# A change to a kernel

A Trainium2 kernel in raw Bass. Each change is traced through the code before it is run; then its result is given, and at the end why.

## The inputs

The reference program's inputs, by name, type and shape:

~~~text
x: float32 [4, 256, 128]
ctx_512: float32 [4, 256, 64]
L0_attn_in_w_cls: float32 [384, 128]
L0_attn_in_b_cls: float32 [384]
L0_attn_out_w_cls: float32 [128, 128]
L0_attn_out_b_cls: float32 [128]
L0_attn_in_w_loc: float32 [384, 128]
L0_attn_in_b_loc: float32 [384]
L0_attn_out_w_loc: float32 [128, 128]
L0_attn_out_b_loc: float32 [128]
L0_xattn_Wk: float32 [128, 128]
L0_xattn_bk: float32 [128]
L0_xattn_Wq: float32 [128, 128]
L0_xattn_bq: float32 [128]
L0_xattn_Wv: float32 [128, 128]
L0_xattn_bv: float32 [128]
L0_xattn_Wck: float32 [64, 128]
L0_xattn_bck: float32 [128]
L0_xattn_Wcq: float32 [128, 128]
L0_xattn_bcq: float32 [128]
L0_xattn_Wcv: float32 [64, 128]
L0_xattn_bcv: float32 [128]
L0_xattn_Wp: float32 [128, 128]
L0_xattn_bp: float32 [128]
L0_ffn_norm_weight: float32 [128]
L0_ffn_router_weight: float32 [16, 128]
L0_ffn_router_bias: float32 [16]
L0_ffn_fc1_weight: float32 [16, 512, 128]
L0_ffn_fc1_bias: float32 [16, 512]
L0_ffn_fc2_weight: float32 [16, 128, 512]
L0_ffn_fc2_bias: float32 [16, 128]
L1_attn_w_ln_z: float32 [128, 128]
L1_attn_b_ln_z: float32 [128]
L1_attn_w_dt: float32 [128, 128]
L1_attn_b_dt: float32 [128]
L1_attn_w_y: float32 [128, 128]
L1_attn_b_y: float32 [128]
L1_attn_w_yact: float32 [128, 128]
L1_attn_b_yact: float32 [128]
L1_attn_h0: float32 [128]
L1_attn_w_fc: float32 [512, 128]
L1_attn_b_fc: float32 [512]
L1_attn_w_fcact: float32 [512, 128]
L1_attn_b_fcact: float32 [512]
L1_attn_w_out: float32 [128, 512]
L1_attn_b_out: float32 [128]
L1_attn_g_sio: float32 [128]
L1_attn_g_ffn: float32 [128]
L1_xattn_Wq: float32 [128, 128]
L1_xattn_bq: float32 [128]
L1_xattn_Wk: float32 [64, 128]
L1_xattn_bk: float32 [128]
L1_xattn_Wv: float32 [64, 128]
L1_xattn_bv: float32 [128]
L1_xattn_Wo: float32 [128, 128]
L1_xattn_bo: float32 [128]
L1_ffn_Wr: float32 [128, 8]
L1_ffn_W1: float32 [8, 128, 192]
L1_ffn_W2: float32 [8, 192, 128]
L1_ffn_W3: float32 [8, 128, 192]
~~~

## The kernel

This version passes the check below. Parts that the changes do not touch are left out, as marked.

~~~python
import concourse.bass as bass
from concourse import mybir
from collections import namedtuple
from contextlib import ExitStack
F32 = mybir.dt.float32
BF16 = mybir.dt.bfloat16
U32 = mybir.dt.uint32
ALU = mybir.AluOpType
ACT = mybir.ActivationFunctionType
AX = mybir.AxisListType
BATCH, SEQ, D = 4, 256, 128
CTX_D = 64
# ... lines 13 to 15 left out
TILES = BATCH * SEQ // P
# ... lines 17 to 30 left out
W128 = ["cls_q", "cls_k", "cls_v", "cls_o", "loc_q", "loc_k", "loc_v", "loc_o",
        "self_q", "self_k", "self_v", "cross_q", "self_o", "lnz", "dt", "wy", "yact", "enc_q", "enc_o"]
W64 = ["cross_k", "cross_v", "enc_k", "enc_v"]
COLS = ["loc_q", "loc_k", "self_q", "self_k", "cross_q", "cross_k", "enc_q", "enc_k", "cls_q", "cls_k",
        "lnz", "dt", "wy", "yact", "h0", "g_sio", "g_ffn", "fc0", "fc1", "fc2", "fc3",
# ... lines 36 to 59 left out
class Job:
    def __init__(self, kind, b, name, qT, kvT, rows, w, cols, vrow, out=None, first=None):
        self.kind, self.b, self.name = kind, b, name
        self.qT, self.kvT, self.rows = qT, kvT, rows
        self.w, self.cols, self.vrow = w, cols, vrow
# ... lines 65 to 69 left out
def memory(nc, ctx):
# ... lines 71 to 80 left out
    m.bank = [ctx.enter_context(nc.psum_tensor(f"bank{i}", [P, 512], F32)) for i in range(8)]
    m.w128 = sb("w128", [P, len(W128), D])
# ... lines 83 to 85 left out
    m.cols = sb("cols", [P, len(COLS)])
# ... lines 87 to 131 left out
def col(m, name):
    return m.cols[:, COLS.index(name):COLS.index(name) + 1]
# ... lines 134 to 137 left out
def w128(m, name):
    return m.w128[:, W128.index(name), :]
# ... lines 140 to 149 left out
def chain(engine, sem, count=None):
# ... lines 151 to 156 left out
class ClassToken:
    def __init__(self, nc, m, dram, ctx):
# ... lines 159 to 169 left out
        self.uses = [(slot, "cls", i) for i, slot in enumerate(S_CLS[2:])]
# ... lines 171 to 182 left out
    def sync(self, sp, slot):
        m, dram = self.m, self.dram
        if slot == 0:
            sp.dma_start(m.xT[0][:, :], dram["xT"]).then_inc(self.in_x, 16)
            sp.dma_start(m.w128[:, :, :], dram["w128"]).then_inc(self.in_w, 16)
            sp.dma_start(m.cols[:, HEAD_COLS:], dram["cols"][:, HEAD_COLS:]).then_inc(self.in_c, 16)
            by_head = dram["cols"].rearrange("(d g h) c -> g d h c", d=HD, g=2)
            for g in range(2):
                sp.dma_start(m.cols[P // 2 * g:P // 2 * (g + 1), 0:HEAD_COLS], by_head[g, :, :, 0:HEAD_COLS]).then_inc(self.in_c, 16)
# ... lines 192 to 259 left out
    def tensor(self, pe, slot):
        m, t, B = self.m, self.nc.tensor, self.m.bank
# ... lines 262 to 265 left out
        if slot == S_CLS[0]:
            t.matmul(B[3][:, 0:BATCH], w128(m, "cls_q"), m.xT[0][:, 0:TOK:SEQ], start=True, stop=True).then_inc(self.s_q, 1)
            for c in range(2):
                t.matmul(B[c][:, :], w128(m, "cls_k"), m.xT[0][:, 512 * c:512 * c + 512],
                         start=True, stop=True).then_inc(self.s_k, 1)
            for i in range(TILES):
                t.matmul(B[2 + 3 * (i // 4)][:, (i % 4) * D:(i % 4 + 1) * D], m.xT[0][:, i * P:(i + 1) * P],
                         w128(m, "cls_v"), start=True, stop=True).then_inc(self.s_v, 1)
# ... lines 274 to 296 left out
        if slot == S_CLS[4]:
            pe.wait_ge(self.m1_read, self.m1_no["cls", 2])
            pe.wait_ge(self.s_cxe, 1)
            for b in range(BATCH):
                ins = t.matmul(B[7][0:1, b * D:(b + 1) * D], self.cc[:, b:b + 1], w128(m, "cls_o"), start=True, stop=True)
            ins.then_inc(self.m1_full, 1)
    def scalar(self, act, slot):
        m, s, B = self.m, self.nc.scalar, self.m.bank
        link = chain(act, self.achain, self.act_count)
        if slot == 0:
            act.wait_ge(self.in_c, 48)
            link(s.mul(m.qs_cols[:, :], m.cols[:, :], SCALE))
# ... lines 309 to 321 left out
    def vector(self, dve, slot):
        m, v, B = self.m, self.nc.vector, self.m.bank
        link = chain(dve, m.dve_done, m.dve_count)
        if slot == 0:
# ... lines 326 to 328 left out
            for name in H128[0:2]:
                v.tensor_copy(half_dim_head(h128(m, name)), dim_half_head(w128(m, name))).then_inc(self.halves, 1)
        if slot == S_CLS[0] + 1:
            for name in H128[2:]:
                v.tensor_copy(half_dim_head(h128(m, name)), dim_half_head(w128(m, name))).then_inc(self.halves, 1)
# ... lines 334 to 384 left out
F_GATED = 8
# ... lines 386 to 415 left out
def keep_warm(nc, m, bank, times):
    for _ in range(times):
        nc.tensor.matmul(bank[:, :], m.identb[:, :], m.causal_qk[:, 0:4, :], start=True, stop=True)
# ... lines 419 to 432 left out
def attention_pipeline(nc, m, jobs, tag, max_banks, side=None, then=None, cleared=False, fill=16, dve_first=False, tight=False):
# ... lines 434 to 443 left out
    B = m.bank
# ... lines 445 to 449 left out
    out_no = {n: i for i, n in enumerate(outs)}
    masked = {FULL: [], CAUSAL: [(h, "pool") for h in range(HEADS)],
              LOCAL: [(h, ("pe", "pool", "pe", "dve")[h % 4]) for h in range(HEADS)]}
    def kept_by(engine, n, heads=HEADS):
# ... lines 454 to 456 left out
    scaled = [n for n in outs if jobs[n].out["xT"] is None]
# ... lines 458 to 463 left out
    m0_no = {(s, n): i for i, (_, s, n) in enumerate(m0)}
    m1_no = {(s, n): i for i, (_, s, n) in enumerate(m1)}
    with ctx:
# ... lines 467 to 503 left out
        def inside(slot, offset):
            for n, first in enumerate(start):
# ... lines 506 to 524 left out
        def _(sp):
            for slot in range(slots):
# ... lines 527 to 531 left out
                for step, (offset, _) in enumerate(S_STACK):
# ... lines 533 to 540 left out
        def _(pool):
# ... lines 542 to 593 left out
            for slot in range(slots):
# ... lines 595 to 601 left out
                for step, offset in enumerate(S_PARTS):
# ... lines 603 to 606 left out
                if n is not None and jobs[n].out:
                    i = out_no[n]
                    w = 2 * QT if n in scaled else QT
                    pool.wait_ge(var_ready, i + 1)
                    if n in scaled:
                        scaled_variance(nc, m.veps[:, QT:2 * QT], m.mv[:, 0:QT, 1], MOE_EPS).then_inc(veps_ready, 1)
                    g.tensor_scalar(m.veps[:, 0:QT], m.mv[:, 0:QT, 1], LN_EPS, None, ALU.add).then_inc(veps_ready, 1)
                    pool.wait_ge(veps_ready, i + 1 + sum(k <= n for k in scaled))
# ... lines 615 to 620 left out
        def _(pe):
            t = nc.tensor
            for slot in range(slots):
# ... lines 624 to 672 left out
                if n is not None:
                    pe.wait_ge(m0_read, m0_no["ott", n])
                    if steps[n] is not LAST:
                        keep_warm(nc, m, M0, F_OTT)
# ... lines 677 to 683 left out
                if n is not None and jobs[n].out:
                    pe.wait_ge(m0_read, m0_no["yt", n])
                    if steps[n] is not LAST:
                        keep_warm(nc, m, M0, F_YT)
# ... lines 688 to 695 left out
                if nm is not None:
# ... lines 697 to 700 left out
                    if r == 0:
                        if nm == 0:
                            pe.wait_ge(high_in, 1)
                        keep_warm(nc, m, MX[c % NMX], fill if nm == 0 else F_STACK)
                        pe.wait_ge(stack[nm % 4], 16 * TERMS * (nm // 4 + 1))
                    elif slot < S_HEAD:
                        keep_warm(nc, m, PV[0], F_FILL)
# ... lines 708 to 710 left out
                if nh is not None:
                    score_bank_free(pe, nh, h)
                    if h == 0:
                        keep_warm(nc, m, score_bank(nh, h), F_SHIFT)
# ... lines 715 to 775 left out
        def _(act):
            s = nc.scalar
            for slot in range(slots):
# ... lines 779 to 781 left out
                if n is not None:
# ... lines 783 to 786 left out
                    s.activation(m.qk32[n % 2][:, 0:SEQ], M0[:, 0:SEQ], ACT.Identity, bias=j.cols[0], scale=SCALE)
                    s.activation(m.qk32[n % 2][:, SEQ:2 * SEQ], M0[:, SEQ:2 * SEQ], ACT.Identity,
                                 bias=j.cols[1]).then_inc(m0_read, 1)
# ... lines 790 to 836 left out
        def _(dve):
# ... lines 838 to 856 left out
            for slot in range(slots):
# ... lines 858 to 917 left out
                if n is not None and jobs[n].out:
# ... lines 919 to 921 left out
                    if n in scaled:
# ... lines 923 to 952 left out
def layer0_attention(nc, m, dram):
    with ExitStack() as ctx:
# ... lines 955 to 958 left out
        for b in range(BATCH):
            j = Job(LOCAL, b, "local", m.xT[0], m.xT[0], P, (h128(m, "loc_q"), h128(m, "loc_k"), w128(m, "loc_v")),
                    (scol(m, "loc_q"), col(m, "loc_k")), row(m, "loc_v"),
                    out=dict(w=w128(m, "loc_o"), bias="loc_o", x=m.x[0], y=m.x[1], xT=m.xT[1], cls=True, wait=None))
            j.out_of = None
            jobs.append(j)
        for b in range(BATCH):
            j = Job(CAUSAL, b, "self", m.xT[1], m.xT[1], P, (h128(m, "self_q"), h128(m, "self_k"), w128(m, "self_v")),
# ... lines 967 to 969 left out
            j = Job(FULL, b, "cross", m.xT[1], m.ctxT, CTX_D, (h128(m, "cross_q"), h64(m, "cross_k"), w64(m, "cross_v")),
                    (scol(m, "cross_q"), col(m, "cross_k")), row(m, "cross_v"), first=True,
                    out=dict(w=w128(m, "self_o"), bias="self_o", x=m.x[1], y=m.x[2], xT=None, cls=False, wait=b + 1))
# ... lines 973 to 976 left out
def layer1_cross(nc, m, router, last_norm, top2):
    jobs = []
    for b in range(BATCH):
        j = Job(FULL, b, "enc", m.xT[1], m.ctxT, CTX_D, (h128(m, "enc_q"), h64(m, "enc_k"), w64(m, "enc_v")),
                (scol(m, "enc_q"), col(m, "enc_k")), row(m, "enc_v"),
                out=dict(w=w128(m, "enc_o"), bias="enc_o", x=m.x[1], y=m.x[2], xT=m.xT[0], cls=False, wait=None))
# ... lines 983 to 986 left out
def expert_choice(nc, m, dram, ctx, rec):
    part = Core()
    sem = lambda n: m.ctx.enter_context(nc.semaphore("moe_" + n))
    sb = lambda n, s, d=F32: ctx.enter_context(nc.sbuf_tensor("moe_" + n, s, d))
    B = m.bank
# ... lines 992 to 999 left out
    xnT = m.xT[0]
# ... lines 1001 to 1020 left out
    gate = sb("gate", [P, TILES, E0])
# ... lines 1022 to 1053 left out
    part.uses = ([(S_NORM_COL, "norm_col", 0)] + [(slot, "xs", k) for k, (slot, _, _) in enumerate(S_TURN)]
                 + [(slot, "routed", k) for k, (slot, _) in enumerate(S_ROUTED)])
# ... lines 1056 to 1143 left out
    def routed(bank, sequences, done):
        for b in sequences:
            ins = nc.tensor.matmul(bank[QUARTER * b:QUARTER * (b + 1), 0:SEQ], wr[:, :], xnT[:, b * SEQ:(b + 1) * SEQ], start=True, stop=True)
        ins.then_inc(done, 1)
    def tensor(pe, slot):
# ... lines 1149 to 1152 left out
        if slot in S_WARM:
            keep_warm(nc, m, B[0], S_WARM[slot])
        for k, (at, lo, hi) in enumerate(S_TURN):
# ... lines 1156 to 1159 left out
        for k, (at, sequences) in enumerate(S_ROUTED):
# ... lines 1161 to 1164 left out
    def tensor_on(pe):
        t = nc.tensor
        keep_warm(nc, m, B[0], F_LAST)
# ... lines 1168 to 1175 left out
        keep_warm(nc, m, B[7], F_ROUTE)
# ... lines 1177 to 1193 left out
        keep_warm(nc, m, B[7], F_EXPERT)
# ... lines 1195 to 1221 left out
        for r in range(PAIRS):
            if r >= 2:
                pe.wait_ge(h_in, r - 1)
            for half in range(2):
                keep_warm(nc, m, B[7], F_EXPERT)
# ... lines 1227 to 1244 left out
    def weighed_by_norm(bank, lo, hi):
        return nc.scalar.activation(xnT[:, lo * P:hi * P], bank[:, 0:(hi - lo) * P], ACT.Copy, scale=norm_col[:, :])
# ... lines 1247 to 1249 left out
    def scalar(act, slot):
# ... lines 1251 to 1255 left out
        for k, (at, lo, hi) in enumerate(S_TURN):
# ... lines 1257 to 1259 left out
        for k, (at, sequences) in enumerate(S_ROUTED):
# ... lines 1261 to 1264 left out
    def scalar_on(act):
# ... lines 1266 to 1271 left out
        s.activation(gate[:, :, :], lgT[:, :, :], ACT.Exp).then_inc(ex_in, 1)
# ... lines 1273 to 1287 left out
    def vector(dve, slot):
# ... lines 1289 to 1297 left out
        for i, at in enumerate(S_MERGE):
            if slot == at:
                draw(link, three, pooled[:, 0:CAP], three, i)
    def vector_on(dve):
# ... lines 1302 to 1315 left out
        for k, op in enumerate((ALU.is_gt, ALU.is_equal)):
# ... lines 1317 to 1354 left out
        def softmax():
            dve.wait_ge(ex_in, 1)
            link(v.tensor_reduce(red[:, :], gate[:, :, :], AX.X, ALU.add))
            link(v.reciprocal(inv[:, :], red[:, :]))
            link(v.tensor_tensor(gate[:, :, :], gate[:, :, :], inv[:, :].unsqueeze(2).broadcast_to([P, TILES, E0]), ALU.mult))
            link(v.tensor_scalar(pick[:, :, :], posT[:, :, :], 1.0, None, ALU.is_ge))
            link(v.tensor_tensor(gate[:, :, :], gate[:, :, :], pick[:, :, :], ALU.mult))
        def assigned():
            link(v.tensor_reduce(red[:, :], gate[:, :, :], AX.X, ALU.add))
# ... lines 1364 to 1366 left out
            link(v.tensor_tensor(gate[:, :, :], gate[:, :, :], inv[:, :].unsqueeze(2).broadcast_to([P, TILES, E0]), ALU.mult))
        def gate_terms():
            link(v.tensor_copy(gl[:, :, 0, :], gate[:, :, :]))
            link(v.tensor_tensor(grem[:, :, :], gate[:, :, :], gl[:, :, 0, :], ALU.subtract))
# ... lines 1371 to 1419 left out
                ins = v.bn_aggr(m.mv[:, i, :], m.stats[:, i, :])
            ins.then_inc(var_ready, 1)
        def norm_out(k):
            dve.wait_ge(var_ready, k + 1)
            dve.wait_ge(rms_ready, k + 1)
            for i in (2 * k, 2 * k + 1):
                ins = v.tensor_scalar(m.x[1][:, i, :], out_rows(i), m.mv[:, i, 0:1], m.rms[:, i:i + 1], ALU.subtract, ALU.mult)
            if k % 2:
                ins.then_inc(rec.xn_ready, 1)
        spread_of(0)
        spread_of(1)
        norm_out(0)
        spread_of(2)
        norm_out(1)
        spread_of(3)
        norm_out(2)
        norm_out(3)
        rec.vector_on(dve)
    part.sync, part.gpsimd, part.tensor, part.scalar, part.vector = sync, gpsimd, tensor, scalar, vector
    part.sync_on, part.gpsimd_on, part.tensor_on, part.scalar_on, part.vector_on = sync_on, gpsimd_on, tensor_on, scalar_on, vector_on
    return part
def recurrence(nc, m, dram, ctx):
    part = Core()
    sem = lambda n: m.ctx.enter_context(nc.semaphore("rec_" + n))
    sb = lambda n, s, d=F32: ctx.enter_context(nc.sbuf_tensor("rec_" + n, s, d))
    B = m.bank
    a = m.arena
    x3, xr = m.x[0], m.x[2]
    xnT, xn = m.xT[0], m.x[1]
    zg, fg, og, sg, h, yT = [a[:, 8192 + 1024 * i:9216 + 1024 * i] for i in range(6)]
    hid = [a[:, 14336:16384].rearrange("p (f t) -> p f t", f=FT), a[:, 12288:14336].rearrange("p (f t) -> p f t", f=FT)]
    sq = [m.qk32[i][:, :].rearrange("p (t d) -> p t d", d=D) for i in range(2)]
    sil = [m.hid[:, i, :] for i in range(2)]
    ndt = sb("ndt", [P, 1])
    table = sb("table", [P, 1])
    ms_ready, rs_ready, xn_ready, tr_mm, tr_in = [sem(n) for n in ("ms_ready", "rs_ready", "xn_ready", "tr_mm", "tr_in")]
    p_mm, p_in, sg_in, neg, h_ready, y_mm, y_in, yt_mm = [sem(n) for n in (
        "p_mm", "p_in", "sg_in", "neg", "h_ready", "y_mm", "y_in", "yt_mm")]
    ffn_mm, s_in, hid_in, out_mm, var_ready, rstd_ready, zf = [sem(n) for n in (
        "ffn_mm", "s_in", "hid_in", "out_mm", "var_ready", "rstd_ready", "zf")]
    xt_mm, xt_in, rest, ones_in = sem("xt_mm"), sem("xt_in"), sem("rest"), sem("ones_in")
    scaled_in, factors, zeroed = sem("scaled_in"), sem("factors"), sem("zeroed")
    part.xn_ready, part.hid = xn_ready, hid
    def tiles(c):
        return slice(4 * c, 4 * c + 4)
    def cols(c):
        return slice(512 * c, 512 * c + 512)
    def sync_on(sp):
        sp.dma_start(m.fcw[:, 0:4608], dram["last"]).then_inc(m.last_loaded, 16)
    def gpsimd_on(pool):
        g = nc.gpsimd
        def power(c, done, count):
            g.tensor_tensor(m.rstd[:, tiles(c)], m.veps[:, tiles(c)], m.eps[:, 0:1].broadcast_to([P, 4]), ALU.pow).then_inc(done, 1)
            pool.wait_ge(done, count)
        def rows_back():
            link = chain(pool, factors)
            link(g.tensor_scalar(m.rstd[:, :], m.mv[:, :, 1], LN_EPS, None, ALU.add))
            link(g.tensor_tensor(m.rstd[:, :], m.rstd[:, :], m.eps[:, 0:1].broadcast_to([P, TILES]), ALU.pow))
            link(g.tensor_tensor(m.rstd[:, :], m.rstd[:, :], m.veps[:, :], ALU.mult))
            link(g.tensor_tensor(m.rstd[:, :], m.rstd[:, :], m.rms[:, :], ALU.mult))
            for c in range(2):
                pool.wait_ge(xn_ready, c + 1)
                g.tensor_tensor(x3[:, tiles(c), :], xn[:, tiles(c), :], m.rstd[:, tiles(c)].unsqueeze(2).broadcast_to([P, 4, D]),
                                ALU.mult).then_inc(scaled_in, 1)
            pool.wait_ge(scaled_in, 2)
        rows_back()
        stack_rest(nc, m, rest, 0)
        g.memset(m.arena[:, 16384:20480], 0.0).then_inc(zeroed, 1)
        pool.wait_ge(zeroed, 1)
        for c in range(2):
            pool.wait_ge(ms_ready, c + 1)
            power(c, rs_ready, c + 1)
        stack_rest(nc, m, rest, 1)
        pool.wait_ge(rest, 2)
        pool.wait_ge(var_ready, 1)
        power(0, rstd_ready, 1)
    def tensor_on(pe):
        t = nc.tensor
        def transposed(c, count):
            pe.wait_ge(xn_ready, count)
# ... lines 1500 to 1509 stand in the diff
        def gated_back(c):
            pe.wait_ge(y_in, c + 1)
            for i in range(4):
                ins = t.transpose(B[c][:, i * P:(i + 1) * P], yT[:, 512 * c + i * P:512 * c + (i + 1) * P], m.ident[:, :])
            ins.then_inc(yt_mm, 1)
        def unit(u):
            c, f = divmod(u, FT)
            if u >= 3:
                pe.wait_ge(hid_in, u - 2)
            k = 2 + 2 * (u % 3)
            t.matmul(B[k][:, :], m.w_fc[:, f * P:(f + 1) * P], xnT[:, cols(c)], start=True, stop=True)
            t.matmul(B[k + 1][:, :], m.w_act[:, f * P:(f + 1) * P], xnT[:, cols(c)], start=True, stop=True).then_inc(ffn_mm, 1)
        def product_first():
            pe.wait_ge(hid_in, FT)
            for i in range(4):
                for f in range(FT):
# ... lines 1526 to 1542 stand in the diff
        transposed(1, 4)
        unit(2)
        unit(3)
        pe.wait_ge(tr_in, 4)
        unit(4)
        product_first()
        unit(5)
        unit(6)
        unit(7)
        pe.wait_ge(zf, 1)
        for i in range(4):
            ins = t.transpose(B[0][:, i * P:(i + 1) * P], m.x[1][:, i, :], m.ident[:, :])
        ins.then_inc(xt_mm, 1)
    def scalar_on(act):
        s = nc.scalar
        def turned(c, g, count):
            act.wait_ge(tr_mm, count)
            s.activation(xnT[:, cols(c)], B[c][:, :], ACT.Copy, scale=col(m, g)).then_inc(tr_in, 1)
        def silu(u):
            act.wait_ge(ffn_mm, u + 1)
            if u >= 2:
                act.wait_ge(hid_in, u - 1)
            s.activation(sil[u % 2], B[3 + 2 * (u % 3)][:, :], ACT.Silu, bias=col(m, f"act{u % FT}")).then_inc(s_in, 1)
        s.mul(ndt[:, :], col(m, "dt"), -1.0).then_inc(neg, 1)
        act.wait_ge(neg, 1)
# ... lines 1568 to 1574 stand in the diff
            act.wait_ge(p_mm, 3 * c + 2)
            s.activation(zg[:, cols(c)], B[3 + 3 * c][:, :], ACT.Sigmoid, bias=col(m, "lnz")).then_inc(p_in, 1)
            act.wait_ge(p_mm, 3 * c + 3)
            s.activation(sg[:, cols(c)], B[4 + 3 * c][:, :], ACT.Sigmoid, bias=col(m, "yact")).then_inc(sg_in, 1)
        act.wait_ge(neg, 2)
        s.activation(table[:, :], ndt[:, :], ACT.Silu).then_inc(neg, 1)
        turned(0, "g_ffn", 3)
        silu(0)
        silu(1)
        turned(1, "g_ffn", 4)
        for u in range(2, 2 * FT):
            silu(u)
        act.wait_ge(xt_mm, 1)
        s.copy(m.xT[1][:, cols(0)], B[0][:, :]).then_inc(xt_in, 1)
    def vector_on(dve):
        v = nc.vector
        link = chain(dve, m.dve_done, m.dve_count)
        def by_tile(t):
            return t.rearrange("p (t d) -> p t d", d=D)
        def squares(x, c):
            link(v.tensor_tensor(sq[c], x[:, tiles(c), :], x[:, tiles(c), :], ALU.mult))
            link(v.tensor_reduce(m.veps[:, tiles(c)], sq[c], AX.X, ALU.add))
            v.tensor_scalar(m.veps[:, tiles(c)], m.veps[:, tiles(c)], 1.0 / D, RMS_EPS, ALU.mult, ALU.add).then_inc(ms_ready, 1)
        def scaled(x, c, count):
# ... lines 1599 to 1607 stand in the diff
        def gate(c):
            dve.wait_ge(sg_in, c + 1)
            link(v.scalar_tensor_tensor(out=sg[:, cols(c)], in0=B[4 + 3 * c][:, :], scalar=col(m, "yact"), in1=sg[:, cols(c)],
                                        op0=ALU.add, op1=ALU.mult))
        def gated(c):
            dve.wait_ge(y_mm, c + 1)
            v.scalar_tensor_tensor(out=yT[:, cols(c)], in0=B[c][:, :], scalar=col(m, "wy"), in1=sg[:, cols(c)],
                                   op0=ALU.add, op1=ALU.mult).then_inc(y_in, 1)
        def added(c):
            dve.wait_ge(yt_mm, c + 1)
            dve.wait_ge(scaled_in, c + 1)
            link(v.tensor_tensor(xr[:, tiles(c), :], by_tile(B[c][:, :]), x3[:, tiles(c), :], ALU.add))
        def residual(c):
            link(v.tensor_tensor(xr[:, tiles(c), :], xr[:, tiles(c), :], x3[:, tiles(c), :], ALU.add))
            link(v.tensor_tensor(xr[:, tiles(c), :], xr[:, tiles(c), :],
                                 row(m, "mlp_out").unsqueeze(1).broadcast_to([P, 4, D]), ALU.add))
        def hidden(u):
            c, f = divmod(u, FT)
            dve.wait_ge(s_in, u + 1)
            v.scalar_tensor_tensor(out=hid[c][:, f, :], in0=B[2 + 2 * (u % 3)][:, :],
                                   scalar=col(m, f"fc{f}"), in1=sil[u % 2], op0=ALU.add, op1=ALU.mult).then_inc(hid_in, 1)
        def spread_first():
            dve.wait_ge(out_mm, 1)
            link(v.tensor_tensor(xr[:, tiles(0), :], xr[:, tiles(0), :], by_tile(B[0][:, :]), ALU.add))
            for i in range(4):
                link(v.bn_stats(m.stats[:, i, :], xr[:, i, :]))
            for i in range(4):
                ins = v.bn_aggr(m.mv[:, i, :], m.stats[:, i, :])
            link(ins)
            v.tensor_scalar(m.veps[:, tiles(0)], m.mv[:, tiles(0), 1], LN_EPS, None, ALU.add).then_inc(var_ready, 1)
        def norm_first():
            dve.wait_ge(rstd_ready, 1)
# ... lines 1640 to 1655 stand in the diff
        hidden(0)
        residual(1)
        for u in range(1, FT + 1):
            hidden(u)
        spread_first()
        hidden(FT + 1)
        norm_first()
        for u in range(FT + 2, 2 * FT):
            hidden(u)
    part.sync_on, part.gpsimd_on, part.tensor_on, part.scalar_on, part.vector_on = sync_on, gpsimd_on, tensor_on, scalar_on, vector_on
    return part
class LastNorm:
    def __init__(self, nc, m, hid):
        self.nc, self.m, self.hid = nc, m, hid
        self.table = m.sb("late_table", [P, 1])
        sem = lambda n: m.ctx.enter_context(nc.semaphore("late_" + n))
        self.uses = [(S_NORMED, "normed", 0)]
        self.var_ready, self.rstd_ready, self.z_ready, self.out_mm, self.exp_in = [sem(n) for n in (
            "var_ready", "rstd_ready", "z_ready", "out_mm", "exp_in")]
    def sync(self, sp, slot):
        pass
    def gpsimd(self, pool, slot):
        m = self.m
        if slot == S_POWER:
            pool.wait_ge(self.var_ready, 1)
            self.nc.gpsimd.tensor_tensor(m.rstd[:, 4:TILES], m.veps[:, 4:TILES], m.eps[:, 0:1].broadcast_to([P, 4]),
                                                                                      ALU.pow).then_inc(self.rstd_ready, 1)
            pool.wait_ge(self.rstd_ready, 1)
            shift = m.rms[:, 4:TILES]
            self.nc.gpsimd.tensor_tensor(shift, m.mv[:, 4:TILES, 0], m.rstd[:, 4:TILES], ALU.mult).then_inc(self.rstd_ready, 1)
            pool.wait_ge(self.rstd_ready, 2)
            self.nc.gpsimd.tensor_scalar(shift, shift, -1.0, None, ALU.mult).then_inc(self.rstd_ready, 1)
            pool.wait_ge(self.rstd_ready, 3)
        if slot == S_NEEDED:
            pool.wait_ge(self.z_ready, 1)
    def tensor(self, pe, slot):
        m = self.m
        if slot == S_PRODUCT:
            for i in range(4):
                for f in range(FT):
                    ins = self.nc.tensor.matmul(m.bank[1][:, i * D:(i + 1) * D], self.hid[:, f, i * P:(i + 1) * P],
                                                m.w_out[:, f, :], start=(f == 0), stop=(f == FT - 1))
            ins.then_inc(self.out_mm, 1)
        if slot == S_MAX:
            pe.wait_ge(self.var_ready, 1)
        if slot == S_NORMED:
            pe.wait_ge(self.m1_read, self.m1_no["normed", 0])
            pe.wait_ge(self.z_ready, 1)
            for i in range(4):
                ins = self.nc.tensor.transpose(m.bank[7][:, i * P:(i + 1) * P], m.x[1][:, 4 + i, :], m.ident[:, :])
            ins.then_inc(self.m1_full, 1)
        if slot == S_NEEDED:
            pe.wait_ge(self.m1_read, self.m1_no["normed", 0] + 1)
    def scalar(self, act, slot):
        m = self.m
        if slot == S_SUMMED:
            self.nc.scalar.activation(self.table[:, :], m.eps[:, 0:1], ACT.Exp).then_inc(self.exp_in, 1)
        if slot == S_NORM:
            act.wait_ge(self.rstd_ready, 3)
            for i in range(4, TILES):
                ins = self.nc.scalar.activation(m.x[1][:, i, :], m.x[2][:, i, :], ACT.Identity, bias=m.rms[:, i:i + 1],
                                                scale=m.rstd[:, i:i + 1])
            ins.then_inc(self.z_ready, 1)
        if slot == S_NORMED + 1:
            act.wait_ge(self.m1_full, self.m1_no["normed", 0] + 1)
            self.nc.scalar.copy(m.xT[1][:, 512:TOK], m.bank[7][:, :]).then_inc(self.m1_read, 1)
    def vector(self, dve, slot):
        m, v = self.m, self.nc.vector
        link = chain(dve, m.dve_done, m.dve_count)
        xr, second = m.x[2], slice(4, TILES)
        if slot == S_SUMMED:
            dve.wait_ge(self.out_mm, 1)
            link(v.tensor_tensor(xr[:, second, :], xr[:, second, :], m.bank[1][:, :].rearrange("p (t d) -> p t d", d=D), ALU.add))
            for i in range(4, TILES):
                link(v.bn_stats(m.stats[:, i, :], xr[:, i, :]))
            for i in range(4, TILES):
                ins = v.bn_aggr(m.mv[:, i, :], m.stats[:, i, :])
            link(ins)
            v.tensor_scalar(m.veps[:, second], m.mv[:, second, 1], LN_EPS, None, ALU.add).then_inc(self.var_ready, 1)
class Router:
    def __init__(self, nc, m, out, ctx):
        self.nc, self.m, self.out = nc, m, out
        sem = lambda n: m.ctx.enter_context(nc.semaphore("top_" + n))
        sb = lambda n, s, d=F32: ctx.enter_context(nc.sbuf_tensor("top_" + n, s, d))
        self.uses = [(slot, "lg", n) for n, slot in enumerate(S_LOGITS)] + [(S_COMB, "comb", 0)]
# ... lines 1741 to 1783 left out
    def combination(self, dve, link, c):
        v, ts = self.nc.vector, slice(4 * c, 4 * c + 4)
        dve.wait_ge(self.iot, 2)
        for k, t in enumerate((self.comb, self.comb2)):
# ... lines 1788 to 1840 left out
    def vector(self, dve, slot):
        m, v = self.m, self.nc.vector
        link = chain(dve, m.dve_done, m.dve_count)
        for n, first in enumerate(S_LOGITS):
# ... lines 1845 to 1859 left out
class Top2:
    def __init__(self, nc, m, out, router):
        self.nc, self.m, self.out, self.router = nc, m, out, router
        sem = lambda n: m.ctx.enter_context(nc.semaphore("top_" + n))
        B, a = m.bank, m.arena
# ... lines 1865 to 1875 left out
        m, t, B = self.m, self.nc.tensor, self.m.bank
# ... lines 1877 to 1912 left out
    def gated(self, dve, u):
        v = self.nc.vector
        c, f = divmod(u, HT)
        dve.wait_ge(self.s_in, u + 1)
        v.tensor_tensor(self.sil[u % 2], self.m.bank[2 * (u % 2) + 1][:, :], self.sil[u % 2], ALU.mult).then_inc(self.gs_in, 1)
        dve.wait_ge(self.gs_in, u + 1)
        if f % 3 == 0:
            dve.wait_ge(self.router.spread[c][f // 3], 64)
        if u >= 2:
            dve.wait_ge(self.o_mm, u - 1)
        v.tensor_tensor(self.hid[u % 2], self.router.weighing[c][:, f, :], self.sil[u % 2], ALU.mult).then_inc(self.hid_in, 1)
# ... lines 1924 to 1936 left out
    def vector(self, dve, slot):
        if slot - 2 in S_UNITS:
            self.gated(dve, S_UNITS.index(slot - 2))
    def sync_on(self, sp):
# ... lines 1941 to 1943 left out
        for k, (lo, hi) in enumerate(self.parts):
# ... lines 1945 to 1947 left out
    def gpsimd_on(self, pool):
        m, g = self.m, self.nc.gpsimd
        for k, (lo, hi) in enumerate(self.parts):
# ... lines 1951 to 1969 left out
    def vector_on(self, dve):
# ... lines 1971 to 1991 left out
        for u in range(len(S_UNITS) - 1, 2 * HT):
            self.gated(dve, u)
# ... lines 1994 to 2011 left out
def kernel(**inputs):
# ... lines 2013 to 2022 left out
    mats = {"cls_q": cw[0].T, "cls_k": cw[1].T, "cls_v": cw[2].T, "cls_o": a["L0_attn_out_w_cls"].T,
# ... lines 2024 to 2026 left out
            "lnz": a["L1_attn_w_ln_z"].T, "dt": a["L1_attn_w_dt"].T, "wy": a["L1_attn_w_y"].T, "yact": a["L1_attn_w_yact"].T,
# ... lines 2028 to 2030 left out
    cols = {"loc_q": heads_last(lb[0]), "loc_k": heads_last(lb[1]), "self_q": heads_last(a["L0_xattn_bq"]),
            "self_k": heads_last(a["L0_xattn_bk"]), "cross_q": heads_last(a["L0_xattn_bcq"]),
            "cross_k": heads_last(a["L0_xattn_bck"]), "enc_q": heads_last(a["L1_xattn_bq"]), "enc_k": heads_last(a["L1_xattn_bk"]),
            "cls_q": cb[0], "cls_k": cb[1], "lnz": a["L1_attn_b_ln_z"], "dt": a["L1_attn_b_dt"], "wy": a["L1_attn_b_y"],
            "yact": a["L1_attn_b_yact"], "h0": a["L1_attn_h0"], "g_sio": a["L1_attn_g_sio"], "g_ffn": a["L1_attn_g_ffn"]}
    for i in range(FT):
        cols[f"fc{i}"] = a["L1_attn_b_fc"][i * P:(i + 1) * P]
        cols[f"act{i}"] = a["L1_attn_b_fcact"][i * P:(i + 1) * P]
# ... lines 2039 to 2044 left out
    arrays = {
# ... lines 2046 to 2048 left out
        "w128": np.stack([mats[n] for n in W128], axis=1),
        "w64": np.stack([mats64[n] for n in W64], axis=1),
        "cols": np.stack([cols[n] for n in COLS], axis=1),
# ... lines 2052 to 2071 left out
~~~

## The check

Each version is built for the chip and then run in the instruction-level simulator with its race detector on. The run must end, and the outputs must be finite and agree with the reference within bounds. A version can fail by a data race, a semaphore race, a deadlock, NaN or inf, wrong values, a read of memory that it has not written, or a refusal by the build. The simulator fills memory that was never written with NaN and refuses most reads of bytes that still belong to an earlier tile.

## Change 1, to the kernel above

~~~diff
--- before.py
+++ after.py
@@ -1500,10 +1500,8 @@
             for i in range(4):
                 ins = t.transpose(B[c][:, i * P:(i + 1) * P], xn[:, 4 * c + i, :], m.ident[:, :])
             ins.then_inc(tr_mm, 1)
-        def projections(c):
-            pe.wait_ge(tr_in, c + 1)
-            for k, name in enumerate(("dt", "lnz", "yact")):
-                t.matmul(B[2 + 3 * c + k][:, :], w128(m, name), xnT[:, cols(c)], start=True, stop=True).then_inc(p_mm, 1)
+        def projection(c, k):
+            t.matmul(B[2 + 3 * c + k][:, :], w128(m, ("dt", "lnz", "yact")[k]), xnT[:, cols(c)], start=True, stop=True).then_inc(p_mm, 1)
         def mixed(c):
             pe.wait_ge(h_ready, 2 * c + 2)
             t.matmul(B[c][:, :], w128(m, "wy"), h[:, cols(c)], start=True, stop=True).then_inc(y_mm, 1)
@@ -1526,17 +1524,22 @@
                     ins = t.matmul(B[0][:, i * D:(i + 1) * D], hid[0][:, f, i * P:(i + 1) * P],
                                    m.w_out[:, f, :], start=(f == 0), stop=(f == FT - 1))
             ins.then_inc(out_mm, 1)
-        for c in range(2):
-            transposed(c, c + 1)
-        for c in range(2):
-            projections(c)
-        for c in range(2):
-            mixed(c)
-        for c in range(2):
-            gated_back(c)
+        transposed(0, 1)
+        pe.wait_ge(tr_in, 1)
+        for k in range(3):
+            projection(0, k)
+        transposed(1, 2)
+        pe.wait_ge(tr_in, 2)
+        projection(1, 0)
+        projection(1, 1)
+        mixed(0)
+        projection(1, 2)
+        gated_back(0)
+        mixed(1)
         keep_warm(nc, m, B[7], F_GATED)
         pe.wait_ge(m.mlp_loaded, 48)
         transposed(0, 3)
+        gated_back(1)
         pe.wait_ge(tr_in, 3)
         unit(0)
         unit(1)
@@ -1568,7 +1571,6 @@
         s.activation(table[:, :], ndt[:, :], ACT.Sigmoid).then_inc(neg, 1)
         for c in range(2):
             turned(c, "g_sio", c + 1)
-        for c in range(2):
             act.wait_ge(p_mm, 3 * c + 1)
             s.activation(og[:, cols(c)], B[2 + 3 * c][:, :], ACT.Sigmoid, bias=ndt[:, :], scale=-1.0)
             s.activation(fg[:, cols(c)], B[2 + 3 * c][:, :], ACT.Sigmoid, bias=col(m, "dt"))
@@ -1599,9 +1601,10 @@
             dve.wait_ge(rs_ready, count)
             v.tensor_tensor(xn[:, tiles(c), :], x[:, tiles(c), :], m.rstd[:, tiles(c)].unsqueeze(2).broadcast_to([P, 4, D]),
                             ALU.mult).then_inc(xn_ready, 1)
-        def scans(c):
+        def added_gates(c):
             dve.wait_ge(p_in, c + 1)
             link(v.tensor_tensor(fg[:, cols(c)], fg[:, cols(c)], zg[:, cols(c)], ALU.mult))
+        def scans(c):
             for b in range(2 * c, 2 * c + 2):
                 sl = slice(b * SEQ, (b + 1) * SEQ)
                 v.tensor_tensor_scan(h[:, sl], og[:, sl], fg[:, sl], col(m, "h0"), ALU.mult, ALU.add).then_inc(h_ready, 1)
@@ -1640,16 +1643,20 @@
             for i in range(4):
                 link(v.tensor_scalar(m.x[1][:, i, :], xr[:, i, :], m.mv[:, i, 0:1], m.rstd[:, i:i + 1], ALU.subtract, ALU.mult))
             v.sem_inc(zf, 1)
-        for c in range(2):
-            scans(c)
-            gate(c)
-        for c in range(2):
-            gated(c)
-        for c in range(2):
-            added(c)
-            squares(xr, c)
-        for c in range(2):
-            scaled(xr, c, c + 1)
+        added_gates(0)
+        scans(0)
+        gate(0)
+        gated(0)
+        added_gates(1)
+        added(0)
+        squares(xr, 0)
+        scans(1)
+        scaled(xr, 0, 1)
+        gate(1)
+        gated(1)
+        added(1)
+        squares(xr, 1)
+        scaled(xr, 1, 2)
         residual(0)
         dve.wait_ge(zeroed, 1)
         value_ones(nc, m, ones_in)
~~~

### Trace

1. The hunks, in order.
 - PE: `projections(c)` becomes `projection(c, k)`. It has the same banks `B[2 + 3*c + k]` and the same `p_mm` increments, but `pe.wait_ge(tr_in, c + 1)` moves out to the caller.
 - PE order: two-chunk loops become an interleaving over B[0], B[1], B[2..7] and `xn_ready`, `tr_in`, `h_ready`, `y_in`. `gated_back(1)` moves below `keep_warm(nc, m, B[7], F_GATED)` and `transposed(0, 3)`.
 - ACT: the second `for c in range(2)` goes, so `turned(1)` follows all of chunk 0's sigmoids.
 - DVE: `scans` splits into `added_gates` (`p_in`, fg, zg) and `scans` (h, `h_ready`).
 - DVE order: chunk 0 runs through `added(0)`, `squares(xr, 0)` before `scans(1)`. `scaled(xr, 0, 1)` comes before `gate(1)`.

2. Projections without their own wait. `pe.wait_ge(tr_in, 1)` stands before `projection(0, 0..2)`, and `pe.wait_ge(tr_in, 2)` before `projection(1, 0)`. `p_mm` is 1, 2, 3 for banks 2, 3, 4, then 4, 5, 6 for banks 5, 6, 7. ACT's waits `3*c+1`, `3*c+2`, `3*c+3` match that order. `("dt", "lnz", "yact")[k]` gives the old names. The weights keep their chunk.

3. Does ACT's merged loop hang? ACT does `turned(0)` at `tr_mm` 1, then waits for `p_mm` 1 to 3. PE issues those after `tr_in` 1, which `turned(0)` supplies. ACT then waits for `tr_mm` 2, from `transposed(1, 2)`, which needs only `xn_ready` 2. Next come `p_mm` 4, 5, 6. The sixth follows `mixed(0)`, which waits `h_ready` 2, from `scans(0)` after `p_in` 1. Nothing is circular here.

4. DVE against PE, chunk 0. `gate(0)` waits `sg_in` 1, supplied after `p_mm` 3. `gated(0)` waits `y_mm` 1, from `mixed(0)`. `added_gates(1)` waits `p_in` 2, supplied after `p_mm` 5, which precedes `mixed(0)`. `added(0)` waits `yt_mm` 1, from `gated_back(0)` on `y_in` 1. `scans(1)` then gives `h_ready` 3 and 4. The chain runs through.

5. The tail for deadlock. `scaled(xr, 0, 1)` waits `rs_ready` 1, which Pool gives after `ms_ready` 1 from `squares(xr, 0)`. It raises `xn_ready` to 3, so PE's `transposed(0, 3)` runs. DVE's `gated(1)` waits `y_mm` 2 from `mixed(1)`, which PE issued before `keep_warm`. `gated_back(1)` then gets `y_in` 2, and `added(1)` gets `yt_mm` 2. No cycle shows.

6. Can the third `xn_ready` increment meet an earlier wait for 2? PE's wait for 2 precedes `projection(1, 0)`, which leads to `p_in` 2, `scans(1)` and `scaled(xr, 0, 1)`. Pool's wait for 2 precedes `pool.wait_ge(scaled_in, 2)` and `power(0, ...)`, which supplies `rs_ready` 1. Both waits have passed before the third increment.

7. Bank 0. `mixed(0)` overwrites the transposed input after `turned(0)` read it (`tr_in` 1). `gated_back(0)` overwrites it after `gated(0)` read it (`y_in` 1). `transposed(0, 3)` follows `xn_ready` 3, raised after `added(0)`, whose result is linked. Bank 0 is ordered.

8. Bank 1. `mixed(1)` follows `tr_in` 2, the end of `turned(1)`'s read. `gated_back(1)` follows `y_in` 2, so `gated(1)` has read the bank before the transposes overwrite it.

9. SBUF. `scaled(xr, 0, 1)` writes xn tiles 0 to 3: PE's earlier transposes of them reached ACT through `tr_mm`, and Pool's read of them is behind `scaled_in`. ACT's `turned(0, "g_ffn", 3)` rewrites xnT columns 0 to 511 after `p_mm` 6, so all projections have read xnT. `squares(xr, 0)` writes veps after `scaled_in` 1, which Pool raises only after its linked read of veps. These are covered.

10. Bank 7 has three users in this part. `projection(1, 2)` writes `B[2 + 3 + 2]`, which is B[7], at `p_mm` 6. ACT reads `B[4 + 3*c]`, B[7] for c = 1, into sg and increments `sg_in` to 2. `gate(1)` on DVE reads `in0=B[4 + 3 * c][:, :]`, again B[7]. Then `keep_warm(nc, m, B[7], F_GATED)` writes `bank[:, :]` with `start=True` eight times. What makes PE hold that until `gate(1)` has read?

11. Before the change, `gated_back(1)` stood above `keep_warm`, and its `pe.wait_ge(y_in, c + 1)` meant `y_in` 2. That comes from `gated(1)`, which follows the linked `gate(1)` on DVE. Now the PE waits above `keep_warm` are `y_in` 1 (`gated_back(0)`) and `h_ready` 4 (`mixed(1)`). The `mlp_loaded` wait is below it.

12. `h_ready` 4 comes from the last scan of `scans(1)`. In the new DVE order `scaled(xr, 0, 1)` and then `gate(1)` come after that scan, so `h_ready` 4 says nothing of `gate(1)`. Does another wait close it? `y_in` 1 is from `gated(0)`, earlier still. `scans(1)` rests on `p_in` 2, which ACT raises before its `sg` read of B[7], so ACT's read is unordered as well.

13. The result: eight 512-column writes to all of B[7] follow `mixed(1)` on PE, while DVE may still wait for `rs_ready` 1 and only later read B[7] in `gate(1)`. The write and the read touch the same bytes on different engines, with no semaphore path from read to write. The Trainium skill's PSUM page says two engines on one bank and quadrant at once collide and the chip does not arbitrate; program order on PE gives no order against DVE.

14. Units after that. `unit(0)` and `unit(1)` write banks 2 to 5 after `gated_back(1)`'s `y_in` 2; their old readers are done. `unit(2)` writes banks 6 and 7, also after it. Only `keep_warm` is exposed.

15. Weighing. Steps 3 to 5 find no hang and steps 7 to 9 no other overlap. The B[7] fault holds on every schedule, as no ordering exists. Left to run, the yact product would also be overwritten by warm-up values, giving wrong numbers, but the race detector should meet the unordered PE write and DVE or ACT read of bank 7 first. The forecast is a data race on B[7].

Verdict before the run: it fails with a data race (chance of passing: 4 in 100).

### Result

The version failed with a data race.

~~~text
PsumBankConflict: PSUM bank conflict (core 0): PE WRITE(bank7) and the earlier Activation READ(bank7) both use PSUM bank 7, partitions 0-31, and nothing orders them: the earlier instruction is Activation instruction #303 and engine PE is only synchronized with Activation instructions through #302.
Prior Instruction I-4735 : ACT Activation wait:S[rec_p_mm]>=6 out=[dt.float32@arena_set+11776:[[20480, 128], [1, 512]]] in=[dt.float32@bank7_set:[[512, 128], [1, 512]], dt.float32@cols_set+13:[[25, 128], [1, 1]], 1, 0] func=ActivationFunctionType.Sigmoid  update:S[rec_sg_in]++1
Current Instruction I-3783 :  PE Matmult out=[dt.float32@bank7_set:[[512, 128], [1, 512]]] in=[dt.bfloat16@causal_qk_set:[[512, 128], [1, 512]], dt.bfloat16@identb_set:[[128, 128], [1, 128]]] start_tensor_calc=True stop_tensor_calc=True tile_size=(128, 128) tile_position=(0, 0) 
~~~

## Trying a fix

Steps 10 to 13 found it: the current instruction is the `F_GATED` warm-up on PE, and Activation #303 is chunk 1's `sg` read at `rec_p_mm` 6. `h_ready` 4 reaches only `p_in` 2, #302. Bank 2 needs only chunk 0's reads, already ordered.

~~~diff
--- before.py
+++ after.py
@@ -1537,5 +1537,5 @@
         gated_back(0)
         mixed(1)
-        keep_warm(nc, m, B[7], F_GATED)
+        keep_warm(nc, m, B[2], F_GATED)
         pe.wait_ge(m.mlp_loaded, 48)
         transposed(0, 3)
~~~

ACT's last reads of bank 2, for `og` and `fg` of chunk 0, precede `p_in` 1, so `h_ready` 4 covers them before the warm-up. `unit(0)` overwrites the warm-up values with `start=True` on the same engine, and bank 7 stays intact for `gate(1)` and `gated_back(1)`'s later users. No wait or count is added, so no new deadlock arises. A fault in the new DVE order that this one hid is the remaining risk. Chance of passing: 88 in 100.

The patched version passed the check.

The run confirms that bank 2 is ordered before the warm-up and that no second fault shows in the simulator; the patched version was not run on a chip. The patch cures the fault and adds no wait, so the change's order stays whole. The forecast's "`gated_back(1)`'s later users" is wrong for bank 7: `gated_back(1)` writes `B[1]`. A `pe.wait_ge(y_in, 2)` above `keep_warm` would be another mend, with more order; it was not run.

## Why change 1 failed

The rule is in the message and on the Trainium skill's PSUM page: accesses by two engines to one bank and quadrant must be ordered. In the original kernel the wait for `y_in` 2 in `gated_back(1)` protected the bank, since `gated(1)` follows `gate(1)`, which waits `sg_in` 2.

A chip could be harmed too (not run): accesses that overlap in time collide without arbitration, and if the warm-up runs before `gate(1)`, `gate(1)` reads warm-up values in place of the product.

The trace in hindsight. The forecast before the first run was right, and steps 10 to 13 decided it. Step 12 has the reported pair: `scans(1)` rests on `p_in` 2, "which ACT raises before its `sg` read of B[7]". Step 13 puts `gate(1)` on DVE first, where the message names the ACT read; both are unordered. Step 11's list of PE waits leaves out `xn_ready` 1 and 2, `tr_in` 1 and 2, and `h_ready` 2, none of which orders either read. The `link` claims in steps 7, 9 and 11 rest on `chain`, whose body is left out. The patched version's pass settles, for the simulator, the doubts of steps 3 to 9 and 14 about hangs and other overlaps.

To carry over. When a block with a wait is moved below a dummy write such as `keep_warm`, list every access by another engine to the dummy's bank that must come before the write. For each, check that a wait still above the write counts an increment ordered after that access, not merely after an earlier instruction on the same engine.
